# A change to a kernel

A Trainium2 kernel in raw Bass. Each change is traced through the code before it is run; then its result is given, and at the end why.

## The inputs

From the reference program:

~~~python
kernel_name = 'mk_xattn_seq_d2_seqx_r4_0f86f0'
~~~

The reference program's inputs, by name, type and shape:

~~~text
x: float32 [4, 512, 512]
ctx_2048: float32 [4, 64, 512]
mask_BxS2_bf1: bool [4, 64]
mask_BxS2_ik0: int32 [4, 64]
L0_xattn_ln1_w: float32 [512]
L0_xattn_ln1_b: float32 [512]
L0_xattn_q_w: float32 [512, 512]
L0_xattn_q_b: float32 [512]
L0_xattn_k_w: float32 [512, 512]
L0_xattn_k_b: float32 [512]
L0_xattn_v_w: float32 [512, 512]
L0_xattn_v_b: float32 [512]
L0_xattn_cproj_w: float32 [512, 512]
L0_xattn_cproj_b: float32 [512]
L0_xattn_ln2_w: float32 [512]
L0_xattn_ln2_b: float32 [512]
L0_xattn_fc_w: float32 [512, 2048]
L0_xattn_fc_b: float32 [2048]
L0_xattn_proj_w: float32 [2048, 512]
L0_xattn_proj_b: float32 [512]
L1_xattn_q_w: float32 [512, 512]
L1_xattn_q_b: float32 [512]
L1_xattn_kv_w: float32 [512, 1024]
L1_xattn_kv_b: float32 [1024]
L1_xattn_out_w: float32 [512, 512]
L1_xattn_out_b: float32 [512]
L1_xattn_postnorm_w: float32 [512]
L1_xattn_mlp_w1: float32 [512, 2048]
L1_xattn_mlp_b1: float32 [2048]
L1_xattn_mlp_w2: float32 [2048, 512]
L1_xattn_mlp_b2: float32 [512]
~~~

## The kernel

This version passes the check below. Parts that the changes do not touch are left out, as marked.

~~~python
from contextlib import ExitStack
import concourse.bass as bass
from concourse import mybir
F32 = mybir.dt.float32
F32R = mybir.dt.float32r
U8 = mybir.dt.uint8
I32 = mybir.dt.int32
ACT = mybir.ActivationFunctionType
ALU = mybir.AluOpType
AX_X = mybir.AxisListType.X
ds = bass.ds
P = 128
B, S, D = 4, 512, 512
C = 64
H, HD = 16, 32
INNER = 4 * D
KT = D // P
TT = S // P
HG = P // HD
G = H // HG
NK = S + C
ROWMASK, ROWMAX = 3 * HD, 3 * HD + 1
VW = 2 * HD + 2
BIG = 2.0 ** 126
PRING = 5
# ... lines 26 to 35 left out
        self.before = mlp_units
NU_MLP = 2 * KT * NGRP
LAYERS = [Layer(0, 0, 0), Layer(1, NU_MLP, 6 * KT)]
STEPS = [(j, t) for j in range(HG) for t in range(TT + 1)]
NSTEP = len(STEPS)
BSTEP = G * NSTEP
SCALE0, SCALE1 = HD ** -0.5, 1.0 / HD
TURN = 17
OPEN_NORM = 4
EARLY = H - HG
LAG = 4
def max_items(i):
    return range(max(i - 2, 0) * 10 // 7, min(max(i - 1, 0) * 10 // 7, NSTEP)) if i < 16 else range(0)
# ... lines 49 to 62 left out
        turn = [(TURN + 0.5, 1, f"R{c + 1}")] if c + 1 < G else [] if last else [(TURN + 0.5, 1, "nR0")]
        out += [u for _, _, u in sorted(fillers(c, last) + turn)]
    out += [f"B{k}" for k in range(KT)] if last else ["nV0", "nV1", "B0", "nV2", "B1", "nV3", "B2", "nV4", "B3"]
    return out + [f"O{t}" for t in range(TT)]
FIRST = ([f"nT{k}" for k in range(KT)] + ["nC", "nQ0", "nK0", "nKC0", "nQ1", "nK1", "nKC1"]
         + [f"nV{t}" for t in range(TT)] + ["nR0", f"nV{TT}"])
def first_max(t, part):
    at = 2 * t + part
    return range((5 * at + 1) // 2, (5 * (at + 1) + 1) // 2)
BODIES1 = {False: results(False), True: results(True)}
FIRST0 = ["C", "T0", "K0", "T1", "K1", "T2", "T3", "Q0", "Q1"]
def results0(first, last):
    p = (lambda *ts: []) if first else (lambda *ts: [f"pO{t}" for t in ts])
    n = (lambda *us: []) if last else (lambda *us: [f"n{u}" for u in us])
    out = ["Q2", "V"] + p(0) + ["Q3"]
    out += n("C") + p(1) + n("T0", "K0", "T1", "K1", "T2")
    out += p(2) + n("T3") + p(3) + n("Q0")
    out += n("Q1")
    return out + ([f"O{t}" for t in range(TT)] if last else [])
FRONT, BODY, REAR = "front", "body", "rear"
UNITS0 = {FRONT: results0(True, False), BODY: results0(False, False), REAR: results0(False, True)}
USES0 = len(UNITS0[BODY])
BEGIN0 = {FRONT: len(FIRST0), BODY: len(FIRST0) + len(UNITS0[FRONT]) - USES0}
BEGIN0[REAR] = BEGIN0[BODY]
def use0(u, kind=None):
    return FIRST0.index(u) if kind is None else BEGIN0[kind] + UNITS0[kind].index(u)
def since(b, per, n):
    return b * per + ((max(n, 0) if isinstance(b, int) and b == 0 else n) + ONE)
def split_by_act(names):
    return [u for u in names if u.lstrip("n")[0] not in "RBO"]
USES, SPLITS = len(BODIES1[False]), len(split_by_act(BODIES1[False]))
def use1(u, last=False, first=False):
    return FIRST.index(u) if first else len(FIRST) + BODIES1[last].index(u)
def split1(u, last=False, first=False):
    return split_by_act(FIRST).index(u) if first else \
        len(split_by_act(FIRST)) + split_by_act(BODIES1[last]).index(u)
def hi_by_act(i):
# ... lines 100 to 106 stand in the diff
    return sum(lo_by_pool(m) == lo_by_pool(i) for m in range(i + 1))
HI_POOL = sum(not hi_by_act(m) for m in range(BSTEP))
LO_POOL = sum(lo_by_pool(m) for m in range(BSTEP))
STACK = 16 * 13
def stack_count(c):
    return 16 * 7 if c < 2 else STACK
def at(base, b, per, n):
    return b * per + (base + max(n, 0) + ONE)
def program(nc, x, ctx, mask_bool, mask_int, w, x1, xm, x2, q_parts, k_parts, out):
    es = ExitStack()
    with es:
        def sb(name, shape, dt):
            return es.enter_context(nc.sbuf_tensor(name, shape, dt))
        started = []
        def sem(name):
            started.append(es.enter_context(nc.semaphore(name)))
            return started[-1]
        bank = [es.enter_context(nc.psum_tensor(f"bank{i}", [P, 512], F32)) for i in range(8)]
        W = sb("W", [P, 4, 2, KT, D], F32R)
        raw = sb("raw", [P, 2, D], F32)
        ident = sb("ident", [P, P], F32)
        cols = sb("cols", [P, 80], F32)
        brow = sb("brow", [P, D], F32)
        stats = sb("stats", [P, TT, 6], F32)
        mv = sb("mv", [P, TT, 2], F32)
        sdev = sb("sdev", [P, TT], F32)
        rstd = sb("rstd", [P, TT], F32)
        anyk = sb("anyk", [P, B], F32)
        rows_ = sb("rows_", [P, 2 * B * C], F32R)
        NR_ATT = (2 * KT * S + 2 * KT * C + 2 * HG * S + 2 * HG * NK + 5 * H * VW
                  + 2 * PRING * S)
        NR_MLP = 2 * KT * B * S + 2 * 4 * S + 3 * HALF * D
        RA = sb("RA", [P, max(NR_ATT, NR_MLP)], F32R)
        NF_ATT = TT * D + D + PRING * S + 2 * S + KT * S + 4 * 16 + 2 * S + 2 * NK
        NF_MLP = B * TT * D + TT * D
        FA = sb("FA", [P, max(NF_ATT, NF_MLP)], F32)
        def cut(arena, sizes):
            o, parts = 0, []
            for n in sizes:
                parts.append(arena[:, o:o + n])
                o += n
            return parts
        kbias = rows_[32:33, :].rearrange("p (l n) -> p l n", l=2)
        nT = rows_[0:H, 0:2 * P].rearrange("p (s n) -> p s n", s=2)
        zeros = rows_[H:H + 1, :].bitcast(F32)
        ones = rows_[33:34, :].bitcast(F32)
        pick = rows_[C:C + EARLY, :].bitcast(F32)
        pick_last = rows_[3 * HD:3 * HD + HG * TT, :].bitcast(F32)
        xT_, cT_, QS_, KS_, VP_, ph_, pl_ = cut(RA, [
            2 * KT * S, 2 * KT * C, 2 * HG * S, 2 * HG * NK, 5 * H * VW, PRING * S, PRING * S])
        xT = xT_.rearrange("p (h k n) -> p h k n", h=2, k=KT)
        cT = cT_.rearrange("p (h k n) -> p h k n", h=2, k=KT)
        QS = QS_.rearrange("p (s j n) -> p s j n", s=2, j=HG)
        KS = KS_.rearrange("p (s j n) -> p s j n", s=2, j=HG)
# ... lines 161 to 166 stand in the diff
        qt = qt_.bitcast(F32R).rearrange("p (h n) -> p h n", h=2)
        kt = kt_.bitcast(F32R).rearrange("p (h n) -> p h n", h=2)
        pf = pf_.rearrange("p (r n) -> p r n", r=PRING)
        sg = sg_.rearrange("p (r n) -> p r n", r=2)
        oa = oa_.rearrange("p (k n) -> p k n", k=KT)
        tok = tok_.rearrange("p (t n) -> p t n", t=TT)
        ctok = ct_[0:C, :]
        s_early = ct_[C:C + EARLY, :]
        s_last = ct_[3 * HD:3 * HD + HG * TT, 0:P]
        nm_main, nm_ctx, nm = nm_[:, 0:16], nm_[:, 16:32], nm_[:, 32:48]
        xT0_, cT0_, qg_, KB_, VB_, kk_, KM_, first_, PT_, aT_ = cut(RA, [
            2 * KT * S, 2 * KT * P, 2 * 2 * S, 2 * G * HG * C, 2 * G * PAIRS * P, 2 * G * C,
            B * HG * C, P, 2 * PAIRS * 2 * S, 2 * KT * S])
        xT0 = xT0_.rearrange("p (h k n) -> p h k n", h=2, k=KT)
        cT0 = cT0_.rearrange("p (h k n) -> p h k n", h=2, k=KT)
        qg = qg_.rearrange("p (r h n) -> p r h n", r=2, h=2)
        KB = KB_.rearrange("p (h c n) -> p h c n", h=2, c=G)
        VB = VB_.rearrange("p (h c a n) -> p h c a n", h=2, c=G, a=PAIRS)
        kk = kk_.rearrange("p (h n) -> p h n", h=2)
        PT = PT_.rearrange("p (r a h n) -> p r a h n", r=2, a=PAIRS, h=2)
        aT = aT_.rearrange("p (h k n) -> p h k n", h=2, k=KT)
        tok0_, res0_, ex_, pn_, ctok0, kf, HM, mx_, sm_, rc_, wk_ = cut(FA, [
            TT * D, TT * D, 2 * S, 4 * S, D, G * C, HG, 16, 16, 16, KT * D])
        tok0 = tok0_.rearrange("p (t n) -> p t n", t=TT)
        res0 = res0_.rearrange("p (t n) -> p t n", t=TT)
        ex = ex_.rearrange("p (r n) -> p r n", r=2)
        pn = pn_.rearrange("p (r n) -> p r n", r=4)
        mx = mx_.rearrange("p (r n) -> p r n", r=2)
        sm = sm_.rearrange("p (r n) -> p r n", r=2)
        rc = rc_.rearrange("p (r n) -> p r n", r=2)
        first_w = [t.rearrange("p (k n) -> p k n", k=KT) for t in (wk_, pn_, res0_, wk_)]
        yT_, g_, *ahead_ = cut(RA, [2 * KT * B * S, 2 * 4 * S] + 3 * [HALF * D])
        yT = yT_.rearrange("p (b h k n) -> p b h k n", b=B, h=2, k=KT)
        gs = g_.rearrange("p (h r n) -> p h r n", h=2, r=4)
        acc_, nt_ = cut(FA, [B * TT * D, TT * D])
        nt_ = nt_.rearrange("p (r t n) -> p r t n", r=2, t=HALF)
        nt, gf = nt_[:, 0, :, :], nt_[:, 1, :, :]
# ... lines 204 to 220 left out
        pb_free = sem("pb_free")
# ... lines 222 to 232 left out
        p_lo = sem("p_lo")
        p_lo_pool = sem("p_lo_pool")
        pv_step = sem("pv_step")
# ... lines 236 to 327 left out
        def _(sp):
# ... lines 329 to 393 left out
            def attention1():
# ... lines 395 to 399 left out
                def stack(nb, c, half, xs=(0, 1)):
                    to = stacked[c % 2][half]
                    heads = slice(2 * half, 2 * half + 2)
                    for x in xs:
                        dst_, src_, order_ = ((QS, q_parts, (0, 0, 1)), (KS, k_parts, (0, 1, 0)))[x]
                        wait_apart(sp, (parted[x][c % 2], at(0, nb, 32, 16 * (c // 2 + 1))))
                        rows_of = src_[c % 2].rearrange("(j p) h n -> p j h n", p=HD)
                        for r, part in enumerate(order_):
                            sp.dma_start(dst_[r * HD:(r + 1) * HD, c % 2, heads, :].bitcast(F32),
# ... lines 409 to 418 left out
                def batch(b, last):
                    def sums(h):
                        sp.wait_ge(sg_ready, at(0, b, H, h + 1))
                        row = sg[2 * HD:2 * HD + 1, h % 2, :]
# ... lines 423 to 432 left out
                    for c in range(G):
# ... lines 434 to 437 left out
                        def pair(half, xs=(0, 1)):
                            wait_apart(sp, (s_full, at(0, b, BSTEP, NSTEP * c + 2 * (TT + 1) * (half + 1))))
# ... lines 440 to 450 left out
                        if ahead:
                            wait_apart(sp, (pb_free, at(0, b, USES, use1(f"{pre}Q{nc_}", last) + 1)))
                            parts(0, nb, nc_)
                        sums(HG * c)
                        if ahead:
                            pair(0, (0,))
                            wait_apart(sp, (pb_free, at(0, b, USES, use1(f"{pre}KC{nc_}", last) + 1)))
                            parts(1, nb, nc_)
                        sums(HG * c + 1)
                        if not (last and c == G - 1):
                            u = f"R{c + 1}" if c + 1 < G else "nR0"
                            wait_apart(sp, (pb_free, at(0, b, USES, use1(u, last) + 1)))
# ... lines 463 to 468 left out
                    sums(H - 1)
                    if last:
                        wait_apart(sp, (p_lo, at(0, b, BSTEP - LO_POOL, BSTEP - LO_POOL)),
# ... lines 472 to 474 left out
                    for t in range(TT):
                        wait_apart(sp, (pb_free, at(0, b, USES, use1(f"O{t}", last) + 1)))
# ... lines 477 to 481 left out
                for c in range(2):
                    sp.wait_ge(pb_free, use1(f"nQ{c}", first=True) + 1 + ONE)
# ... lines 484 to 487 left out
                    sp.wait_ge(pb_free, use1(f"nKC{c}", first=True) + 1 + ONE)
# ... lines 489 to 491 left out
                sp.wait_ge(pb_free, use1("nR0", first=True) + 1 + ONE)
# ... lines 493 to 558 left out
        def _(pool):
# ... lines 560 to 572 left out
            for j in range(HG):
                pool.memset(HM[j * HD:(j + 1) * HD, j:j + 1], 1.0).then_inc(zeroed, 1)
            pool.wait_ge(zeroed, 4 + HG + ONE)
            pool.memset(first_[0:1, :].bitcast(F32), 1.0).then_inc(zeroed, 1)
            def split(dsts, srcs, u, before):
# ... lines 578 to 582 left out
                for (hi, lo), s in zip(dsts, srcs):
                    last = pool.tensor_tensor(lo, s, hi.bitcast(F32), ALU.subtract)
# ... lines 585 to 662 left out
                                           ex[:, u % 2, :].rearrange("p (m n) -> p m n", m=8),
                                           rc[:, u % 2, :].unsqueeze(2).to_broadcast([P, 8, C]),
                                           ALU.mult).then_inc(prob_ready, 1)
                def residual(b, ago):
                    pool.wait_ge(res_loaded, since(b, 16 * TT, 16 * TT * (1 - ago)))
                    for t in range(TT):
                        pool.tensor_tensor(res0[:, t, :], res0[:, t, :], brow[:, :], ALU.add).then_inc(res_biased, 1)
                def batch(b, kind, more=()):
                    if kind != FRONT:
                        residual(b, 1)
                    for c in range(1, G):
                        if c == G - 1 and kind != REAR:
                            spread(b + 1, b)
                        probs(b, c)
                        if kind == FRONT and c == 1:
                            weights_lo(1)
                        for _ in range(2):
                            next(more, None) if more else None
                    if kind != REAR:
                        probs(b + 1, 0)
                    else:
                        residual(b, 0)
                pool.wait_ge(brow_loaded, 16 + ONE)
                pool.wait_ge(consts, 4 + ONE)
                spread(0, None)
                probs(0, 0)
                batch(0, FRONT)
                with pool.Fori(1, B - 1) as b:
                    batch(b, BODY)
                more = mlp_group_weights(LAYERS[0], 0)
                batch(B - 1, REAR, more)
                for _ in more:
                    pass
            def attention1():
                def batch(b, last):
                    more = mlp_group_weights(LAYERS[1], 0) if last else None
                    for n in range(BSTEP):
# ... lines 700 to 706 stand in the diff
                            pool.tensor_scalar(ph[0:m, r, :], pf[0:m, r, :], 1.0, 0.0,
                                               ALU.mult, ALU.add).then_inc(p_hi, 1)
                        if last and n >= 2 * NSTEP and n % 5 == 0:
                            next(more, None)
                        t, at_t = divmod(n - 3 * NSTEP, TT + 1)
                        if t >= 0 and at_t == 2:
                            wait_apart(pool, (xres_loaded, at(0, b, 16, 16)))
                            pool.tensor_tensor(tok[:, t, :], tok[:, t, :], brow[:, :], ALU.add).then_inc(xres_biased, 1)
                    if last:
                        for _ in more:
                            pass
                pool.wait_ge(brow_loaded, 16 * 3 + ONE)
                with pool.Fori(0, B - 1) as b:
                    batch(b, False)
                batch(B - 1, True)
            def weights_lo(i):
                for k in range(KT):
                    pool.wait_ge(w0_hi, KT * (1, 3)[i] + k + 1 + ONE)
                    pool.tensor_tensor(W[:, (0, 3)[i], 1, k, :], first_w[2 + i][:, k, :],
                                       W[:, (0, 3)[i], 0, k, :].bitcast(F32), ALU.subtract).then_inc(w0_qo, 1)
            weights_lo(0)
            attention0()
            mlp_weights(LAYERS[0], 1)
            attention_weights(LAYERS[1])
            attention1()
            mlp_weights(LAYERS[1], 1)
        @block.scalar
        def _(act):
            def sqrt_mlp(L, nb):
                wait_apart(act, (var_ready, at(base(L, 1), nb, 1, 1)))
                act.activation(sdev[:, :], mv[:, :, 1], ACT.Sqrt,
                               bias=cols[:, NPAR + L.index:NPAR + L.index + 1]).then_inc(sd_ready, 1)
            def turned_mlp(L, nb, u, b3=3):
                wait_apart(act, (t_full, at(base(L, 4), nb, 4, u + 1)))
                src = bank[b3][:, :].rearrange("p (k n) -> p k n", k=2)
                k = 2 * (u % 2)
                for i in range(2):
# ... lines 744 to 746 left out
                    else:
                        op = act.activation(src[:, i, :], src[:, i, :], ACT.Copy, scale=par("post_w", k + i))
                op.then_inc(act_own, 1)
                wait_apart(act, (act_own, at(base(L, 4), nb, 4, u + 1)))
                act.activation(yT[:, nb, 0, k:k + 2, (u // 2) * HALF * P:(u // 2 + 1) * HALF * P], src, ACT.Copy)\
                    .then_inc(y_hi, 1)
            def attention0():
# ... lines 754 to 761 left out
                def turned(nb, b, k, kind=None):
# ... lines 763 to 766 left out
                    act.activation(xT0[:, 0, k, :], src[:, :], ACT.Copy).then_inc(in_hi, 1)
                def context(b, kind=None):
                    src = full(b, "C" if kind is None else "nC", kind)
                    act.activation(cT0[:, 0, :, :], src[:, :].rearrange("p (k n) -> p k n", k=KT),
                                   ACT.Copy).then_inc(in_hi, 1)
                def keys_hi(nb, b, kind=None):
# ... lines 773 to 775 left out
                    act.activation(kk[:, 0, :], kf, ACT.Copy).then_inc(kh_ready, 1)
                def values(b, kind):
# ... lines 778 to 780 left out
                    for i in range(2):
                        for a in range(PAIRS):
                            rows, o = slice(i * C, (i + 1) * C), (2 * a + i) * HD
                            last = act.activation(
                                VB[rows, 0, :, a, o:o + HD],
                                src[rows, :].rearrange("p (c n) -> p c n", c=G)[:, :, o:o + HD], ACT.Copy)
# ... lines 787 to 798 left out
                def p_hi_(b, c):
                    act.wait_ge(o0_full, since(b, G, c - 1))
                    for a in range(PAIRS):
                        act.wait_ge(pt_full, since(b, 2 * G, 2 * c + a + 1))
                        act.activation(PT[:, c % 2, a, 0, :], bank[4 + a][:, :], ACT.Copy).then_inc(pt_hi, 1)
# ... lines 804 to 852 left out
                def weights_hi(i):
                    act.wait_ge(w0_loaded[i], 16 + ONE)
                    for k in range(KT):
                        act.activation(W[:, (1, 2, 0, 3)[i], 0, k, :], first_w[i][:, k, :], ACT.Copy).then_inc(w0_hi, 1)
# ... lines 857 to 860 left out
                turned(0, 0, 0)
                turned(0, 0, 1)
                weights_hi(2)
                keys_hi(0, 0)
                turned(0, 0, 2)
                turned(0, 0, 3)
                q_hi(0, "Q0", None, 0)
                q_hi(0, "Q1", None, 0)
                weights_hi(1)
                act.wait_ge(zeroed, 4 + ONE)
                exp(0, 0)
                weights_hi(3)
                batch(0, FRONT)
                with act.Fori(1, B - 1) as b:
                    batch(b, BODY)
                batch(B - 1, REAR)
            def attention1():
                def full(b, u, last, first):
                    n = use1(u, last, first)
                    act.wait_ge(pb_full, at(0, b, USES, n + 1))
                    return bank[n % 2]
                def hi(b, u, last=False, first=False):
                    kind = u.lstrip("n")
                    if kind[0] in "QK":
                        c = int(kind[-1])
                        own = b + 1 if u[0] == "n" and not first else b
                        if not (first and c == 0):
                            wait_apart(act, (parted["QK".index(kind[0])][(c + 1) % 2],
                                             at(0, own, 32, 16 * ((c - 1) // 2 + 1) if c else 0)))
                    src = full(b, u, last, first)
                    if kind[0] == "T":
                        dst, src = xT[:, 0, int(kind[1:]), :], src[:, :]
                    elif kind == "C":
                        dst, src = cT[:, 0, :, :], src[:, 0:KT * C].rearrange("p (k n) -> p k n", k=KT)
                    elif kind[0] == "V":
                        t = int(kind[1:])
                        if not first:
# ... lines 898 to 903 stand in the diff
                        return
                    else:
                        o, n = (S, C) if kind[1] == "C" else (0, S)
                        act.activation(kt[:, 0, o:o + n], src[:, 0:n], ACT.Identity, bias=par("k_b1", int(kind[-1])))\
                            .then_inc(act_out, 1)
                        return
                    act.activation(dst, src, ACT.Copy).then_inc(act_out, 1)
                def batch(b, last):
                    def exp(n):
                        m, r = C if STEPS[n % NSTEP][1] == TT else P, n % PRING
                        before = n - PRING
                        waits = [(s_full, at(0, b, BSTEP, n + 1))]
                        if before < 0:
                            waits += [(p_lo, at(0, b, BSTEP - LO_POOL, 0)), (p_lo_pool, at(0, b, LO_POOL, 0))]
                        elif lo_by_pool(before):
                            waits += [(p_lo_pool, at(0, b, LO_POOL, lo_count(before)))]
                        else:
                            waits += [(p_lo, at(0, b, BSTEP - LO_POOL, lo_count(before)))]
                        if hi_by_act(n):
                            waits += [(pv_step, at(0, b, BSTEP, n - PRING + 1))]
                        wait_apart(act, *waits)
                        src = bank[4 + n % 2][0:m, :]
                        if hi_by_act(n):
                            act.activation(ph[0:m, r, :], src, ACT.Exp, scale=SCALE1)
                        act.activation(pf[0:m, r, :], src, ACT.Exp, scale=SCALE1).then_inc(p_exp, 1)
                    def o_out(h):
                        wait_apart(act, (pv_step, at(0, b, BSTEP, (h + 1) * (TT + 1))),
                                   (o_moved[h % 2], at(0, b, 128, 16 * (h // 2))), (o_free, at(0, b, H, h - 1)))
                        act.activation(sg[0:2 * HD + 1, h % 2, :], bank[6 + h % 2][0:2 * HD + 1, :], ACT.Copy)\
                            .then_inc(sg_ready, 1)
                    for c in range(G):
                        at_step = {s0 + n: u for s0, n, u in fillers(c, last)}
                        for i in range(NSTEP):
                            n = NSTEP * c + i
                            exp(n)
                            if i in at_step:
                                hi(b, at_step[i], last)
# ... lines 941 to 945 left out
                            if i == NSTEP - 1 and NSTEP in at_step:
                                hi(b, at_step[NSTEP], last)
                    def as_hi_(k):
                        if k == 0:
                            wait_apart(act, (pv_step, at(0, b, BSTEP, BSTEP)))
                        wait_apart(act, (pb_free, at(0, b, USES, use1(f"B{k}", last) + 1)))
                        act.activation(AS[0][:, :, k, :], oa[:, k, :].rearrange("p (t n) -> p t n", t=TT),
                                       ACT.Identity, bias=par("v_b1", k)).then_inc(as_hi, 1)
                    if not last:
                        hi(b, "nV0")
                        hi(b, "nV1")
                        o_out(H - 1)
# ... lines 958 to 964 left out
                    else:
                        o_out(H - 1)
# ... lines 967 to 1010 left out
        def _(dve):
# ... lines 1012 to 1028 left out
            def norm0_apply(nb):
# ... lines 1030 to 1032 left out
                for t in range(TT):
                    last = dve.tensor_scalar(tok0[:, t, :], tok0[:, t, :], mv[:, t, 0:1], rstd[:, t:t + 1],
                                             ALU.subtract, ALU.mult)
# ... lines 1036 to 1058 left out
            def norm_apply(L, q):
# ... lines 1060 to 1062 left out
                for t in range(HALF):
                    i = HALF * (q % 2) + t
                    dst, src = halves[q][:, t, :], raws[L.index][q][:, t, :]
                    if L.index == 0:
                        op = dve.tensor_scalar(dst, src, mv[:, i, 0:1], rstd[:, i:i + 1], ALU.subtract, ALU.mult)
# ... lines 1068 to 1070 left out
            def turned_mlp(L, nb, u, b3=3):
                k, where = 2 * (u % 2), slice((u // 2) * HALF * P, (u // 2 + 1) * HALF * P)
                wait_apart(dve, (y_hi, at(base(L, 4), nb, 4, u + 1)))
                split_lo(yT[:, nb, 1, k:k + 2, where], bank[b3][:, :].rearrange("p (k n) -> p k n", k=2),
                         yT[:, nb, 0, k:k + 2, where], y_ready)
            def split_lo(dst, src, hi, sem_):
                dve.tensor_tensor(dst, src, hi.bitcast(F32), ALU.subtract).then_inc(sem_, 1)
            dve.memset(rows_[0:HD, :].bitcast(F32), 0.0)
            link(dve.memset(rows_[HD:2 * HD, :].bitcast(F32), 1.0))
# ... lines 1080 to 1084 left out
            link(dve.tensor_scalar(maskf[0:1, :], maskf[0:1, :], 1.0, BIG, ALU.subtract, ALU.mult))
# ... lines 1086 to 1095 left out
            dve.tensor_copy(pick.rearrange("p (h n) -> p h n", h=H),
                            ident[C:C + EARLY, C:C + H].unsqueeze(2).to_broadcast([EARLY, H, HD]))
            corner = slice(3 * HD, 3 * HD + HG * TT)
            link(dve.tensor_copy(pick_last.rearrange("p (t j n) -> p t j n", t=TT, j=HG),
                                 ident[corner, corner].rearrange("p (j t) -> p t j", t=TT)
                                 .unsqueeze(3).to_broadcast([HG * TT, TT, HG, HD])))
            dve.memset(cols[:, NPAR + 2:NPAR + 3], 0.0).then_inc(consts, 1)
            def attention0():
                def turned(nb, k, u, kind=None):
                    dve.wait_ge(in_hi, at(0, nb, KT + 1, k + 2))
                    split_lo(xT0[:, 1, k, :], bank[use0(u, kind) % 2][:, :], xT0[:, 0, k, :], pb0_free)
                def context(nb, u, kind=None):
                    dve.wait_ge(in_hi, at(0, nb, KT + 1, 1))
                    split_lo(cT0[:, 1, :, :], bank[use0(u, kind) % 2][:, :].rearrange("p (k n) -> p k n", k=KT),
# ... lines 1110 to 1118 left out
                def keys_lo(nb):
                    dve.wait_ge(kh_ready, at(0, nb, 1, 1))
                    split_lo(kk[:, 1, :], kf, kk[:, 0, :], kl_ready)
                def values(b, kind):
                    src = bank[use0("V", kind) % 2]
                    dve.wait_ge(v_hi, at(0, b, 1, 1))
                    for i in range(2):
                        for a in range(PAIRS):
                            rows, o = slice(i * C, (i + 1) * C), (2 * a + i) * HD
                            last = dve.tensor_tensor(
                                VB[rows, 1, :, a, o:o + HD],
                                src[rows, :].rearrange("p (c n) -> p c n", c=G)[:, :, o:o + HD],
                                VB[rows, 0, :, a, o:o + HD].bitcast(F32), ALU.subtract)
                    last.then_inc(pb0_free, 1)
                def q_lo(of, u, kind=None):
                    c = int(u[-1])
                    dve.wait_ge(q_hi_ready, at(0, of, G, c + 1))
                    dve.scalar_tensor_tensor(out=qg[:, c % 2, 1, :], in0=bank[use0(u, kind) % 2][:, :],
                                             scalar=par("q_b", c), in1=qg[:, c % 2, 0, :].bitcast(F32),
                                             op0=ALU.add, op1=ALU.subtract).then_inc(pb0_free, 1)
                def less_max(b, c):
                    for u in (2 * c, 2 * c + 1):
# ... lines 1141 to 1145 left out
                        dve.tensor_tensor(ex[:, u % 2, :].rearrange("p (m n) -> p m n", m=8), s_,
                                          mx[:, u % 2, :].unsqueeze(2).to_broadcast([P, 8, C]),
                                          ALU.subtract).then_inc(s0_less, 1)
# ... lines 1149 to 1155 left out
                def p_lo_(b, c):
                    for a in range(PAIRS):
                        dve.wait_ge(pt_hi, since(b, 2 * G, 2 * c + a + 1))
                        split_lo(PT[:, c % 2, a, 1, :], bank[4 + a][:, :], PT[:, c % 2, a, 0, :], pt_lo)
                def o_lo_(b, c, ago=0):
                    dve.wait_ge(o0_hi, since(b, G, c + 1 - G * ago))
                    dve.scalar_tensor_tensor(out=aT[:, 1, c, :], in0=bank[6 + c % 2][:, :],
                                             scalar=par("v_b", c), in1=aT[:, 0, c, :].bitcast(F32),
                                             op0=ALU.add, op1=ALU.subtract).then_inc(o0_lo, 1)
# ... lines 1165 to 1234 left out
                def weights_lo(i):
                    for k in range(KT):
                        dve.wait_ge(w0_hi, KT * (0, 2)[i] + k + 1 + ONE)
                        split_lo(W[:, 1 + i, 1, k, :], first_w[i][:, k, :], W[:, 1 + i, 0, k, :], w0_kv)
                context(0, "C")
                weights_lo(0)
                dve.wait_ge(zeroed, 5 + HG + ONE)
                dve.tensor_copy(KM_[0:1, :].rearrange("p (b j n) -> p b j n", b=B, j=HG),
                                kbias[0:1, 0, :].bitcast(F32).rearrange("p (b n) -> p b n", b=B)
                                .unsqueeze(2).to_broadcast([1, B, HG, C])).then_inc(consts, 1)
                turned(0, 0, "T0")
                keys(0, 0, 0, "K0")
                turned(0, 1, "T1")
                keys(0, 0, 1, "K1")
                keys_lo(0)
                turned(0, 2, "T2")
                turned(0, 3, "T3")
                q_lo(0, "Q0")
                q_lo(0, "Q1")
                weights_lo(1)
                less_max(0, 0)
                inv_sum(0, 0)
                batch(0, FRONT)
                with dve.Fori(1, B - 1) as b:
                    batch(b, BODY)
                batch(B - 1, REAR)
            def attention1():
                def lo(b, u, last=False, first=False):
                    kind = u.lstrip("n")
                    dve.wait_ge(act_out, at(0, b, SPLITS, split1(u, last, first) + 1))
                    src = bank[use1(u, last, first) % 2]
                    if kind[0] == "T":
                        k = int(kind[1:])
                        split_lo(xT[:, 1, k, :], src[:, :], xT[:, 0, k, :], pb_free)
                    elif kind == "C":
                        split_lo(cT[:, 1, :, :], src[:, 0:KT * C].rearrange("p (k n) -> p k n", k=KT),
                                 cT[:, 0, :, :], pb_free)
# ... lines 1272 to 1279 stand in the diff
                                                 op1=ALU.subtract).then_inc(pb_free, 1)
                    else:
                        o, n = (S, C) if kind[1] == "C" else (0, S)
                        dve.scalar_tensor_tensor(out=kt[:, 1, o:o + n], in0=src[:, 0:n], scalar=par("k_b1", int(kind[-1])),
                                                 in1=kt[:, 0, o:o + n].bitcast(F32), op0=ALU.add,
                                                 op1=ALU.subtract).then_inc(pb_free, 1)
                def max_step(nb, c, i):
                    j, t = STEPS[i]
                    dve.wait_ge(mm_full, at(0, nb, BSTEP, NSTEP * c + i + 1))
                    if t < TT:
                        dve.tensor_reduce(nm_main[:, TT * j + t:TT * j + t + 1], bank[2 + i % 2][:, :], AX_X, ALU.max,
                                          negate=True).then_inc(mm_free, 1)
                    else:
                        dve.tensor_reduce(nm_ctx[:, TT * j:TT * j + TT],
                                          bank[2 + i % 2][:, 0:TT * C].rearrange("p (q n) -> p q n", q=TT),
                                          AX_X, ALU.max, negate=True).then_inc(mm_free, 1)
                def max_join(nb, c):
                    dve.wait_ge(mm_free, at(0, nb, BSTEP, NSTEP * (c + 1)))
                    dve.tensor_tensor(nm, nm_main, nm_ctx, ALU.min).then_inc(nm_ready, 1)
                def max_turned(b, u, nb, c, last=False, first=False):
                    n = use1(u, last, first)
                    dve.wait_ge(pb_full, at(0, b, USES, n + 1))
                    dve.wait_ge(maxed[c % 2], at(0, nb, 32, 16 * (c // 2)))
                    dve.tensor_copy(nT[:, c % 2, :], bank[n % 2][0:H, 0:P]).then_inc(pb_free, 1)
                def batch(b, last):
                    def lo_p(n):
                        if n < 0 or lo_by_pool(n):
                            return
                        m, r = C if STEPS[n % NSTEP][1] == TT else P, n % PRING
                        if hi_by_act(n):
# ... lines 1310 to 1316 stand in the diff
                        dve.tensor_tensor(oa[HD * j:HD * j + HD, h // HG, :], bank[6 + h % 2][HD:2 * HD, :],
                                          sg[0:HD, h % 2, :], ALU.add).then_inc(o_free, 1)
                    def inverse(q):
                        if q == 0:
                            for r in range(2):
                                dve.wait_ge(o_moved[r], at(0, b, 128, 16 * EARLY // 2))
                        part = s_early[:, q * P:(q + 1) * P]
                        dve.reciprocal(part, part).then_inc(r_ready, 1)
                    def inverse_last():
                        for r in range(2):
                            dve.wait_ge(o_moved[r], at(0, b, 128, 128))
                        dve.reciprocal(s_last, s_last).then_inc(r_ready, 1)
                    def scaled(k):
                        n = use1(f"B{k}", last)
                        if k == KT - 1:
                            dve.wait_ge(o_free, at(0, b, H, H))
                        dve.wait_ge(pb_full, at(0, b, USES, n + 1))
                        dve.tensor_tensor(oa[:, k, :], bank[n % 2][:, :], oa[:, k, :], ALU.mult).then_inc(pb_free, 1)
                    def as_lo_(k):
                        dve.wait_ge(as_hi, at(0, b, KT, k + 1))
                        dve.scalar_tensor_tensor(
                            out=AS[1][:, :, k, :], in0=oa[:, k, :].rearrange("p (t n) -> p t n", t=TT),
                            scalar=par("v_b1", k), in1=AS[0][:, :, k, :].bitcast(F32),
                            op0=ALU.add, op1=ALU.subtract).then_inc(as_lo, 1)
                    for c in range(G):
                        at_step = {s0 + n + 1: u for s0, n, u in fillers(c, last)}
                        ahead = not (last and c == G - 1)
                        nb, nc_ = (b, c + 1) if c + 1 < G else (b + 1, 0)
                        for i in range(NSTEP):
                            n = NSTEP * c + i
                            if ahead:
                                for m in max_items(i):
                                    max_step(nb, nc_, m)
                                if i == TURN - 1:
                                    max_join(nb, nc_)
                            lo_p(n - 1)
                            if i in at_step:
# ... lines 1354 to 1370 left out
                        for i in (NSTEP, NSTEP + 1):
# ... lines 1372 to 1374 left out
                    o_sum(H - 2)
                    if not last:
# ... lines 1377 to 1382 left out
                        o_sum(H - 1)
# ... lines 1384 to 1393 left out
                    else:
                        o_sum(H - 1)
# ... lines 1396 to 1404 left out
                    for t in range(TT):
# ... lines 1406 to 1408 left out
                        dve.tensor_tensor(tok[:, t, :], bank[n % 2][:, :], tok[:, t, :], ALU.add).then_inc(pb_free, 1)
                for u in FIRST[:FIRST.index("nV0")]:
                    lo(0, u, first=True)
                    if u == "nKC0":
                        dve.memset(VP[:, :, :, 2 * HD:VW].bitcast(F32), 1.0).then_inc(consts, 1)
# ... lines 1414 to 1427 left out
            def mlp(L):
                def batch(b, g, ahead):
                    n0_ = base(L, NGRP * NCH) + g * B * NCH
                    def gelu(i):
# ... lines 1432 to 1436 left out
                        split_lo(gs[:, 1, i, :], gf[:, i % 2, :], gs[:, 0, i, :], g_lo)
# ... lines 1438 to 1479 left out
        def _(pe):
# ... lines 1481 to 1660 left out
            def attention1():
                U = LAYERS[1].before
                def free(b, u, last, first):
                    n = use1(u, last, first)
                    pe.wait_ge(pb_free, at(0, b, USES, n - 1))
                    return bank[n % 2]
                def project(b, u, part, parts, last=False, first=False):
# ... lines 1668 to 1681 left out
                    else:
                        if first:
                            pe.wait_ge(pb_free, use1("nC", first=True) + 1 + ONE)
                            pe.wait_ge(w_lo, U + {"Q": KT, "K": 3 * KT, "V": 5 * KT}[kind[0]] + ONE)
                        elif kind == "Q0":
                            wait_apart(pe, (pb_free, at(0, b, USES, use1("nC", last) + 1)))
# ... lines 1688 to 1693 left out
                                m = C if t == TT else P
                                src = cT[:, a, k, :] if t == TT else xT[:, a, k, t * P:(t + 1) * P]
                                op = pe.matmul(dst[0:m, :], src, W[:, 2, d, k, :], start=start, stop=stop)
                            else:
                                c = int(kind[-1])
                                src, m = (cT, C) if kind[:2] == "KC" else (xT, S)
                                op = pe.matmul(dst[:, 0:m], W[:, "QK".index(kind[0]), a, k, c * P:(c + 1) * P],
                                               src[:, d, k, :], start=start, stop=stop)
                    if part == parts - 1:
                        op.then_inc(pb_full, 1)
                def max_step(nb, c, i):
                    j, t = STEPS[i]
                    if t == 0 and j % 2 == 0:
                        wait_apart(pe, (stacked[c % 2][j // 2], at(0, nb, STACK, stack_count(c))))
                    pe.wait_ge(mm_free, at(0, nb, BSTEP, NSTEP * c + i - 1))
                    if t < TT:
                        pe.matmul(bank[2 + i % 2][:, :], QS[0:ROWMAX, c % 2, j, t * P:(t + 1) * P],
                                  KS[0:ROWMAX, c % 2, j, 0:S], start=True, stop=True).then_inc(mm_full, 1)
                    else:
                        for q in range(TT):
                            op = pe.matmul(bank[2 + i % 2][:, q * C:(q + 1) * C], QS[0:ROWMAX, c % 2, j, q * P:(q + 1) * P],
                                           KS[0:ROWMAX, c % 2, j, S:NK], start=True, stop=True)
                        op.then_inc(mm_full, 1)
                def max_turn(b, u, nb, c, last=False, first=False):
                    dst = free(b, u, last, first)
                    wait_apart(pe, (nm_ready, at(0, nb, G, c + 1)))
                    pe.transpose(dst[0:H, 0:P], nm, ident[:, :]).then_inc(pb_full, 1)
                def batch(b, last):
                    def scores(n):
                        c, i = divmod(n, NSTEP)
                        j, t = STEPS[i]
                        if i == 0:
                            wait_apart(pe, (maxed[c % 2], at(0, b, 32, 16 * (c // 2 + 1))))
                        pe.wait_ge(p_exp, at(0, b, BSTEP, n - 1))
                        m = C if t == TT else P
                        pe.matmul(bank[4 + n % 2][0:m, :], KS[0:ROWMAX + 1, c % 2, j, t * P:t * P + m],
                                  QS[0:ROWMAX + 1, c % 2, j, :], start=True, stop=True).then_inc(s_full, 1)
# ... lines 1731 to 1747 stand in the diff
                            if t == 0:
                                wait_apart(pe, (as_lo, at(0, b, KT, k + 1)))
                            for a, d in HL:
                                op = pe.matmul(dst[:, :], AS[a][:, t, k, :], W[:, 3, d, k, :],
                                               start=(k == 0 and a == 0 and d == 0),
                                               stop=(k == KT - 1 and a == 1))
                        if KT - 1 in ks:
                            op.then_inc(pb_full, 1)
                    def spread_inverse(k):
                        dst = free(b, f"B{k}", last, False)
                        if k in (0, KT - 1):
                            wait_apart(pe, (r_ready, at(0, b, TT + 1, TT + (k == KT - 1))))
                        if k < KT - 1:
                            op = pe.matmul(dst[:, :], pick[:, k * P:(k + 1) * P], s_early, start=True, stop=True)
                        else:
                            for q in range(TT):
                                op = pe.matmul(dst[:, q * P:(q + 1) * P], pick_last[:, q * P:(q + 1) * P], s_last,
                                               start=True, stop=True)
                        op.then_inc(pb_full, 1)
                    for c in range(G):
                        at_step = {s0 + part: (u, part, n) for s0, n, u in fillers(c, last) for part in range(n)}
                        ahead = not (last and c == G - 1)
                        nb, nc_ = (b, c + 1) if c + 1 < G else (b + 1, 0)
                        for i in range(NSTEP):
                            scores(NSTEP * c + i)
                            if ahead:
                                for m in max_items(i):
                                    max_step(nb, nc_, m)
                            if NSTEP * c + i >= LAG:
                                values(NSTEP * c + i - LAG)
                            if i in at_step:
                                u, part, n = at_step[i]
                                project(b, u, part, n, last)
                            if not ahead and i >= 17:
                                spread_inverse(i - 17)
                            if ahead and i == TURN:
                                max_turn(b, f"R{nc_}" if c + 1 < G else "nR0", nb, nc_, last)
# ... lines 1785 to 1827 left out
            def mlp(L):
# ... lines 1829 to 1878 left out
                else:
                    pe.wait_ge(pb_free, at(0, B - 1, USES, use1("O3", True) + 1))
# ... lines 1881 to 1920 left out
~~~

## The check

Each version is built for the chip and then run in the instruction-level simulator with its race detector on. The run must end, and the outputs must be finite and agree with the reference within bounds. A version can fail by a data race, a semaphore race, a deadlock, NaN or inf, wrong values, a read of memory that it has not written, or a refusal by the build. The simulator fills memory that was never written with NaN and refuses most reads of bytes that still belong to an earlier tile.

## Change 1, to the kernel above

~~~diff
--- before.py
+++ after.py
@@ -100,7 +100,7 @@
     return True
 def lo_by_pool(i):
     j, t = STEPS[i % NSTEP]
-    return t in (1, 3) or (t == TT and j % 2 == 0)
+    return t in (1, 3) or (t == 0 and j % 2 == 0)
 def hi_count(i):
     return sum(not hi_by_act(m) for m in range(i + 1))
 def lo_count(i):
@@ -161,6 +161,8 @@
         VP = VP_.rearrange("p (t h n) -> p t h n", t=5, h=H)
         ph = ph_.rearrange("p (r n) -> p r n", r=PRING)
         pl = pl_.rearrange("p (r n) -> p r n", r=PRING)
+        def lo_place(n):
+            return ph[C:P, n % PRING, :] if STEPS[n % NSTEP][1] == TT else pl[:, n % PRING, :]
         AS = [t[:, 0:TT * KT * P].rearrange("p (r k n) -> p r k n", r=TT, k=KT) for t in (ph_, pl_)]
         tok_, ct_, pf_, sg_, oa_, nm_, qt_, kt_ = cut(FA, [
             TT * D, D, PRING * S, 2 * S, KT * S, 4 * 16, 2 * S, 2 * NK])
@@ -700,7 +702,7 @@
                         m, r = C if STEPS[n % NSTEP][1] == TT else P, n % PRING
                         if lo_by_pool(n):
                             wait_apart(pool, (p_exp, at(0, b, BSTEP, n + 1)))
-                            pool.tensor_tensor(pl[0:m, r, :], pf[0:m, r, :], ph[0:m, r, :].bitcast(F32),
+                            pool.tensor_tensor(lo_place(n), pf[0:m, r, :], ph[0:m, r, :].bitcast(F32),
                                                ALU.subtract).then_inc(p_lo_pool, 1)
                         elif not hi_by_act(n):
                             wait_apart(pool, (p_exp, at(0, b, BSTEP, n + 1)), (pv_step, at(0, b, BSTEP, n - PRING + 1)))
@@ -898,6 +900,8 @@
                             wait_apart(act, (pv_step, at(0, b, BSTEP, BSTEP - TT + t)))
                         m = C if t == TT else P
                         dst, src = VP[0:m, t, :, 0:HD], src[0:m, :].rearrange("p (h d) -> p h d", h=H)
+                        if t == TT:
+                            act.activation(VP[C:P, t, :, 0:HD], src, ACT.Copy)
                     elif kind[0] == "Q":
                         act.activation(qt[:, 0, :], src[:, :], ACT.Identity, bias=par("q_b1", int(kind[1:])))\
                             .then_inc(act_out, 1)
@@ -1272,8 +1276,10 @@
                     elif kind[0] == "V":
                         t = int(kind[1:])
                         m = C if t == TT else P
-                        split_lo(VP[0:m, t, :, HD:2 * HD], src[0:m, :].rearrange("p (h d) -> p h d", h=H),
-                                 VP[0:m, t, :, 0:HD], pb_free)
+                        values_, hi_ = src[0:m, :].rearrange("p (h d) -> p h d", h=H), VP[0:m, t, :, 0:HD]
+                        if t == TT:
+                            dve.tensor_tensor(VP[C:P, t, :, HD:2 * HD], values_, hi_.bitcast(F32), ALU.subtract)
+                        split_lo(VP[0:m, t, :, HD:2 * HD], values_, hi_, pb_free)
                     elif kind[0] == "Q":
                         dve.scalar_tensor_tensor(out=qt[:, 1, :], in0=src[:, :], scalar=par("q_b1", int(kind[1:])),
                                                  in1=qt[:, 0, :].bitcast(F32), op0=ALU.add,
@@ -1310,7 +1316,7 @@
                             dve.wait_ge(p_exp, at(0, b, BSTEP, n + 1))
                         else:
                             dve.wait_ge(p_hi, at(0, b, HI_POOL, hi_count(n)))
-                        split_lo(pl[0:m, r, :], pf[0:m, r, :], ph[0:m, r, :], p_lo)
+                        split_lo(lo_place(n), pf[0:m, r, :], ph[0:m, r, :], p_lo)
                     def o_sum(h):
                         j = h % HG
                         dve.wait_ge(sg_ready, at(0, b, H, h + 1))
@@ -1731,17 +1737,18 @@
                     def values(n):
                         j, t = STEPS[n % NSTEP]
                         h = HG * (n // NSTEP) + j
-                        m = C if t == TT else P
                         if t == 0:
                             wait_apart(pe, (o_free, at(0, b, H, h - 1)))
                         if lo_by_pool(n):
                             pe.wait_ge(p_lo_pool, at(0, b, LO_POOL, lo_count(n)))
                         else:
                             pe.wait_ge(p_lo, at(0, b, BSTEP - LO_POOL, lo_count(n)))
-                        v = VP[0:m, t, h, 0:2 * HD + 1]
+                        v = VP[:, t, h, 0:2 * HD + 1]
                         o = bank[6 + h % 2][0:2 * HD + 1, :]
-                        pe.matmul(o, v, ph[0:m, n % PRING, :], start=(t == 0), stop=False)
-                        pe.matmul(o, v, pl[0:m, n % PRING, :], start=False, stop=(t == TT)).then_inc(pv_step, 1)
+                        op = pe.matmul(o, v, ph[:, n % PRING, :], start=(t == 0), stop=(t == TT))
+                        if t < TT:
+                            op = pe.matmul(o, v, pl[:, n % PRING, :], start=False, stop=False)
+                        op.then_inc(pv_step, 1)
                     def output(t, ks):
                         dst = free(b, f"O{t}", last, False)
                         for k in ks:
~~~

### Trace

1. Hunks in order.
 - `lo_by_pool`: the third clause changes from `t == TT` to `t == 0` for even j. It touches the counts on `p_lo` and `p_lo_pool`.
 - `lo_place(n)`: new. It gives `ph[C:P, slot]` for t == TT, else `pl[:, slot]`.
 - Pool low part: the destination becomes `lo_place(n)`.
 - ACT `hi`, V unit with t == TT: one more copy, bank partitions 0-63 to `VP[64:128, 4, :, 0:32]`.
 - DVE `lo`, V unit with t == TT: one more subtract into `VP[64:128, 4, :, 32:64]`.
 - DVE `lo_p`: the destination becomes `lo_place(n)`.
 - PE `values`: all 128 partitions of VP and ph, and a single matmul at t == TT.

2. Counts. HG = 4, TT = 4, so NSTEP = 20, G = 4, BSTEP = 80. The old rule gave Pool 2 steps for each of 16 heads plus one for each of 8 even-j heads, so 40. The new rule gives 32 + 8 = 40. `LO_POOL` stays 40 and DVE keeps 40. `lo_count(n)` is derived from the same function in `exp`, in `values` and in the producers' own tests. Samples under the new rule: n = 0, 1, 3 are Pool (counts 1, 2, 3); n = 2, 4, 5 are DVE (counts 1, 2, 3, since j = 1 is odd). n = 79 is DVE count 40 and n = 78 is Pool count 40. Each semaphore keeps one incrementing engine in the printed lines, so no foreign increment can meet a wait.

3. Ring slots. PRING = 5 and there are TT + 1 = 5 steps per head, and 20 and 80 are multiples of 5. So n % 5 equals t for every n, and slot 4 is always the context step. `ph[64:128, 4, :]` is never overwritten by an `Exp` of another t: `ph[0:m, r, :]` has m = 64 there.

4. Does Pool ever get a destination on other partitions than its sources? The Trainium skill's GPSIMD page says core k serves its own 16 partitions, so a Pool move from 0-63 to 64-127 would be suspect. The new `lo_by_pool` never returns true for t = 4, so Pool only sees `pl[:, r, :]` with m = 128. This closes.

5. DVE at t = 4: inputs are `pf[0:64, 4]` and `ph[0:64, 4]`, output `ph[64:128, 4]`. Both SBUF inputs start at partition 0, in one quadrant, which is what the VectorE page asks of two inputs; only the output starts elsewhere. Shapes are 64 × 512 on all three. Input and output bytes are on different partitions, so there is no in-place overlap. `o_sum` likewise moves across partitions: `bank[...][HD:2 * HD]` and `sg[0:HD]` into `oa[HD * j:...]`.

6. Is that write ordered against the matmul that last read the slot? For n = 9, `exp(9)` waits `pv_step` at 9 - 5 + 1 = 5, met when values(4) is complete. DVE waits `p_exp` at 10, after that exp. So the upper write follows PE's read of step 4. In turn values(9) waits `p_lo` at lo_count(9), and that increment is on the DVE subtract itself. ACT's lower half is covered, because DVE waited `p_exp` before incrementing. This holds in a middle batch too, since every bound carries b × per.

7. Pool at t = 0, even j, now writes `pl[:, 0, :]`. At n = 0 of batch b + 1 this slot aliases `AS[1]`, which DVE wrote and PE read in `output`. Is Pool behind those reads? Pool waits `p_exp` at 1 of the batch. That exp waited `s_full` at 1, and scores(0) is behind the output matmuls on PE, whose matmuls complete in program order by the TensorE page. PE waited `as_lo` before the first output, so DVE's writes precede too. This is the chain that covers slots 1 and 3. For n = 5k with n ≥ 5, `exp` waited for values(n - 5). Closed.

8. `pf` reuse: `exp(5)` has before = 0, Pool's, so it waits `p_lo_pool` at 1. `exp(9)` has before = 4, DVE's, and waits `p_lo` at lo_count(4) = 2 (n = 2 and 4). The first exp of a batch waits for both engines' previous totals, 40 each. SP's wait in the last batch names `p_lo` at 40; the rest of it is left out, but steps 78 and 79 keep their engines.

9. VP upper half on ACT. The source after the reassignment is `src[0:64]` viewed as 16 × 32, and the destination is 64 × 16 × 32. Reading PSUM and writing SBUF is legal for ScalarE. The added copy has no increment; the final `act.activation(dst, src, ACT.Copy).then_inc(act_out, 1)` follows it on a strict FIFO queue. DVE waits `act_out` before reading the bank, so the two engines do not meet in it.

10. VP upper half on DVE: in0 is PSUM partitions 0-63 and in1 is the SBUF lower hi part. One tensor input from PSUM is within the rule. The copy into the upper hi comes from the same data and rounding, so using the lower hi for the remainder is consistent. `split_lo` with `pb_free` comes behind it, so `pb_free` releases the bank after both reads.

11. Overwriting VP for the next batch: nV4 waits `pv_step` at BSTEP - 4 + 4 = 80, meaning every value matmul is done, with all 128 partitions. The last steps are safe. In the first pass nV4 comes without that wait, as its region was last an MLP operand; the upper write sits on ACT directly before the lower one and behind the same `pb_full` wait, hence behind PE's earlier reads.

12. Does PE read anything never written? At t = 4, `VP[64:128, 4, h, 0:65]` needs columns 0:32 (ACT), 32:64 (DVE) and 64. Column 64 comes from `dve.memset(VP[:, :, :, 2 * HD:VW]...)`, which spans all partitions and all five t. `ph[64:128, 4]` comes from step 5. For t < 4 both ph and pl have 128 written partitions. `pl` slot 4 is no longer read.

13. Arithmetic. The old pair at t = 4 summed v·p_hi + v·p_lo over 64 rows. The new single matmul sums the same terms over 128 rows. The ones column gives the sum of p_hi and p_lo. `start` remains only at t = 0 and the last matmul carries `stop=True`. For t < 4 the second matmul has stop False, as before. `pv_step` increments once a step on the last matmul, so its totals stay 80.

14. Deadlock. DVE now handles n = 4 and n = 14 in each group, at i = 5 and 15, through `lo_p(n - 1)`. At i = 5, `max_items(5)` is item 4; PE issues it after scores(5), which needs exp(3). At i = 15 the items are 18 and 19, issued after scores(15). PE's earlier values reach only n = 10, whose low part is now Pool's and needs only exp(10). values(14) stands at PE step 18, after DVE's turn at i = 15. exp(19) needs that low part and comes later still. Odd j already runs this pattern at t = 4. In the last batch Pool does its step at n % 5 == 0 before `next(more, None)`, so the weight work does not hold up that step. The hidden `o_sum` placement cannot be checked, but nothing printed points to a cycle.

15. Weighing. Counts, ring ownership, written bytes, operand partitions and sums all close. The riskiest new access is the DVE write into `ph[C:P, 4, :]`, closed by `dve.wait_ge(p_exp, ...)` behind ACT's `pv_step` wait, with PE's `p_lo` wait on the other side. The remaining doubt is in left-out filler and load lines. The forecast is a pass.

Verdict before the run: it passes the check (chance of passing: 89 in 100).

### Result

The version passed the check. It also gave the right result on a Trainium2 chip.

## Why change 1 passed

A near version failed with a data race:

~~~text
RaceCondition: Serialization hazard (Pool instruction with Q7 core 4 writing SBUF partitions 64-79 then Pool instruction with Q7 core 0 writing SBUF partitions 64-79): the earlier instruction is Pool instruction #274 and engine Pool is only synchronized with Pool instructions through #272 when the current instruction issues; two Q7 cores both reading, or both writing, the same 16 SBUF partitions at the same time can corrupt data and hang the Pool engine (seen on trn2 hardware). Make the Pool engine wait for the earlier instruction's completion before it issues the current one.
Earlier instruction:
[cut]
~~~

From that version to this one:

~~~diff
--- before.py
+++ after.py
@@ -101,5 +101,5 @@
 def lo_by_pool(i):
     j, t = STEPS[i % NSTEP]
-    return t in (1, 3) or (t == TT and j % 2 == 0)
+    return t in (1, 3) or (t == 0 and j % 2 == 0)
 def hi_count(i):
     return sum(not hi_by_act(m) for m in range(i + 1))
~~~

The easiest place to break was the low part of the context step. `lo_place` sends it to `ph[C:P, n % PRING, :]`, an output that starts at partition 64, while `pf[0:m, r, :]` and `ph[0:m, r, :]` start at 0.

A Pool instruction counts its Q7 cores from the operand's start partition (settled fact), so core 0 writes partitions 64-79 there. In a 128-partition low part such as `pl` at t = 3, core 4 writes 64-79. The message states the rule: two Q7 cores both reading, or both writing, the same 16 partitions need a wait for the earlier instruction's completion. The Trainium skill's GPSIMD page adds that consecutive Pool instructions are no barrier between cores.

The near version kept `t == TT and j % 2 == 0` and so gave Pool that write. Pool's only printed wait before it is on `p_exp`, an ACT semaphore. The message names core 4, then core 0, on partitions 64-79, with #274 as the earlier instruction and synchronisation only through #272. Likely the pair is the t = 3 low part and the t = 4 one; the message names no lines.

With `return t in (1, 3) or (t == 0 and j % 2 == 0)`, every Pool low part has m = 128 and goes to `pl` from partition 0, so each core keeps its own 16 partitions. DVE, which has no Q7 cores, does every context step, and Pool keeps 40 of 80 steps.

The trace in hindsight. Step 4 decided it: the new `lo_by_pool` is never true for t = 4, so Pool never gets the shifted output. Its reason was incomplete. It suspected a move from one core's partitions to another's, not two cores of consecutive instructions writing the same 16, and step 15 then named the DVE write as the riskiest access.

Recounted: 40 and 40 low parts, `lo_count(4)` = 2, `max_items(5)` = item 4, `max_items(15)` = items 18 and 19, values(14) at PE step 18.

Step 14 left the placement of `o_sum` open and step 8 the rest of SP's wait; step 11 took the first-pass reuse of VP's region as safe, though its earlier accesses are partly left out. The pass settles these for the simulator; the chip run shows only a right result.

To carry over. When a Pool operand is moved to a new start partition, recount which Q7 core touches each 16 partitions and compare it with the neighbouring Pool instructions, since a wait on another engine's semaphore need not cover Pool's own previous instruction.
